# Rebalancing the tail of the pipeline: softmax normalisation and the FFN hidden residual of the last tiles move from GpSimd to VectorE

A Trainium2 kernel in raw Bass, reviewed for correctness before it was run.

## The reference

~~~python
import numpy as np
import jax
import jax.numpy as jnp
def _softmax(x, axis=-1):
    return jax.nn.softmax(x, axis=axis)
def _gelu(x):
    return jax.nn.gelu(x, approximate=True)
def _silu(x):
    return jax.nn.silu(x)
def _sigmoid(x):
    return jax.nn.sigmoid(x)
def _layernorm(x, axis=-1, eps=1e-05):
    m = jnp.mean(x, axis=axis, keepdims=True)
    v = jnp.var(x, axis=axis, keepdims=True)
    return (x - m) / jnp.sqrt(v + eps)
def _scatter_add(tgt, idx, src, axis=0):
    return tgt.at[idx].add(src)
def _segment_sum(src, seg, n):
    return jax.ops.segment_sum(src, seg, n)
kernel_name = 'mk_decoder_postln_d1_seqx_r4_73246c'
def setup_inputs(seed: int=0):
    np.random.seed(seed)
    _w = jnp.asarray
    def _rec_inputs():
        import jax
        import jax.numpy as jnp
        _rk = jax.random.key(seed)
        x = -0.0003929 + 0.9999 * jax.random.normal(jax.random.fold_in(_rk, 1), (4, 1024, 256), jnp.float32)
        _lenS = 1024 - jax.random.randint(jax.random.fold_in(_rk, 7), (4,), 0, max(1, 1024 // 4) + 1, jnp.int32)
        _lenS2 = 77 - jax.random.randint(jax.random.fold_in(_rk, 8), (4,), 0, max(1, 77 // 4) + 1, jnp.int32)
        _ctx_1024P = jax.random.normal(jax.random.fold_in(_rk, 11), (4, 16, 256), jnp.float32)
        _ctx_1024c = jax.random.dirichlet(jax.random.fold_in(_rk, 511), 0.3 * jnp.ones((16,), jnp.float32), (4, 77))
        _ctx_1024t = jnp.einsum('bsk,bkd->bsd', _ctx_1024c, _ctx_1024P)
        _ctx_1024t = _ctx_1024t * jax.lax.rsqrt(jnp.mean(jnp.square(_ctx_1024t)) + 1e-12) * 0.953939
        ctx_1024 = -0.000514642 + 1.00011 * (_ctx_1024t + 0.3 * jax.random.normal(jax.random.fold_in(_rk, 611), (4, 77, 256), jnp.float32))
        _validS = jnp.arange(1024)[None, :] < _lenS[:, None]
        _validS2 = jnp.arange(77)[None, :] < _lenS2[:, None]
        _causal = jnp.tril(jnp.ones((1024, 1024), dtype=bool))
        mask_BxS2_bk0 = jnp.logical_not(jnp.broadcast_to(_validS2[:, :], (4, 77)))
        return (x, ctx_1024, mask_BxS2_bk0)
    x, ctx_1024, mask_BxS2_bk0 = _rec_inputs()
    def _L0_attn_setup():
        import jax, jax.numpy as jnp
        import numpy as np
        H_HEADS = 16
        STATE_N = 64
        def _mamba2_forward(inp, W_logA, b_logA, W_XBC, b_XBC, W_gate, b_gate, W_out, b_out):
            B, T, D = inp.shape
            H, N = (H_HEADS, STATE_N)
            ch = D // H
            x = inp.reshape(B, T, H, ch)
            logA = jnp.einsum('hoc,bthc->btho', W_logA, x)[..., 0] + b_logA[:, 0]
            XBC = jax.nn.silu(jnp.einsum('hoc,bthc->btho', W_XBC, x) + b_XBC)
            X = XBC[..., :ch]
            Bm = XBC[..., ch:ch + N]
            Cm = XBC[..., ch + N:]
            cum = jnp.cumsum(jnp.swapaxes(logA, 1, 2), axis=-1)
            diff = cum[..., :, None] - cum[..., None, :]
            causal = jnp.tril(jnp.ones((T, T), dtype=bool))
            A_ss = jnp.where(causal, jnp.exp(jnp.where(causal, diff, 0.0)), 0.0)
            G = jnp.einsum('bihn,bjhn->bhij', Cm, Bm)
            Y = jnp.einsum('bhij,bjhc->bihc', A_ss * G, X)
            gate = jnp.einsum('hoc,bthc->btho', W_gate, x) + b_gate
            Yg = (gate * Y).reshape(B, T, D)
            return Yg @ W_out.T + b_out
        key = jax.random.key(seed)
        ks = jax.random.split(key, 9)
        B, T, D = (2, 256, 256)
        H, ch, N = (H_HEADS, D // H_HEADS, STATE_N)
        inp = jax.random.normal(ks[0], (B, T, D), dtype=jnp.float32)
        W_logA = jax.random.normal(ks[1], (H, 1, ch), dtype=jnp.float32) * 0.01
        b_logA = jnp.full((H, 1), -0.05, dtype=jnp.float32)
        W_XBC = jax.random.normal(ks[3], (H, ch + 2 * N, ch), dtype=jnp.float32) * (1.0 / np.sqrt(ch))
        b_XBC = jax.random.normal(ks[4], (H, ch + 2 * N), dtype=jnp.float32) * 0.02
        W_gate = jax.random.normal(ks[5], (H, ch, ch), dtype=jnp.float32) * (1.0 / np.sqrt(ch))
        b_gate = jax.random.normal(ks[6], (H, ch), dtype=jnp.float32) * 0.02
        W_out = jax.random.normal(ks[7], (D, D), dtype=jnp.float32) * (1.0 / np.sqrt(D))
        b_out = jax.random.normal(ks[8], (D,), dtype=jnp.float32) * 0.02
        return {'inp': inp, 'W_logA': W_logA, 'b_logA': b_logA, 'W_XBC': W_XBC, 'b_XBC': b_XBC, 'W_gate': W_gate, 'b_gate': b_gate, 'W_out': W_out, 'b_out': b_out}
    _L0_attn_all = _L0_attn_setup()
    _L0_attn_in = {k: v for k, v in _L0_attn_all.items() if k in ('W_logA', 'b_logA', 'W_XBC', 'b_XBC', 'W_gate', 'b_gate', 'W_out', 'b_out')}
    del _L0_attn_all
    def _L0_xattn_setup():
        import jax, jax.numpy as jnp
        import numpy as np
        DIM = 256
        HEADS = 16
        HEAD_DIM = DIM // HEADS
        B, N, S = (4, 1024, 128)
        key = jax.random.key(seed)
        ks = jax.random.split(key, 9)
        scale = DIM ** (-0.5)
        return {'x': jax.random.normal(ks[0], (B, N, DIM), dtype=jnp.float32), 'context': jax.random.normal(ks[1], (B, S, DIM), dtype=jnp.float32), 'context_mask': jax.random.uniform(ks[2], (B, S)) < 0.2, 'q_w': jax.random.normal(ks[3], (DIM, DIM), dtype=jnp.float32) * scale, 'q_b': jnp.zeros((DIM,), dtype=jnp.float32), 'kv_w': jax.random.normal(ks[4], (DIM, 2 * DIM), dtype=jnp.float32) * scale, 'kv_b': jnp.zeros((2 * DIM,), dtype=jnp.float32), 'proj_w': jax.random.normal(ks[5], (DIM, DIM), dtype=jnp.float32) * scale, 'proj_b': jnp.zeros((DIM,), dtype=jnp.float32)}
    _L0_xattn_all = _L0_xattn_setup()
    _L0_xattn_in = {k: v for k, v in _L0_xattn_all.items() if k in ('q_w', 'q_b', 'kv_w', 'kv_b', 'proj_w', 'proj_b')}
    del _L0_xattn_all
    def _L0_ffn_setup():
        import jax, jax.numpy as jnp
        import numpy as np
        HIDDEN = 256
        INTER = 1024
        key = jax.random.key(seed)
        k1, k2, k3, k4, k5 = jax.random.split(key, 5)
        hidden_states = jax.random.normal(k1, (4, 512, HIDDEN), dtype=jnp.float32)
        W1 = jax.random.normal(k2, (HIDDEN, INTER), dtype=jnp.float32) * (1.0 / np.sqrt(HIDDEN))
        b1 = jax.random.normal(k3, (INTER,), dtype=jnp.float32) * 0.02
        W2 = jax.random.normal(k4, (INTER, HIDDEN), dtype=jnp.float32) * (1.0 / np.sqrt(INTER))
        b2 = jax.random.normal(k5, (HIDDEN,), dtype=jnp.float32) * 0.02
        return {'hidden_states': hidden_states, 'W1': W1, 'b1': b1, 'W2': W2, 'b2': b2}
    _L0_ffn_all = _L0_ffn_setup()
    _L0_ffn_in = {k: v for k, v in _L0_ffn_all.items() if k in ('W1', 'b1', 'W2', 'b2')}
    del _L0_ffn_all
    return {'x': x, 'ctx_1024': ctx_1024, 'mask_BxS2_bk0': mask_BxS2_bk0, 'L0_attn_W_logA': _L0_attn_in['W_logA'], 'L0_attn_b_logA': _L0_attn_in['b_logA'], 'L0_attn_W_XBC': _L0_attn_in['W_XBC'], 'L0_attn_b_XBC': _L0_attn_in['b_XBC'], 'L0_attn_W_gate': _L0_attn_in['W_gate'], 'L0_attn_b_gate': _L0_attn_in['b_gate'], 'L0_attn_W_out': _L0_attn_in['W_out'], 'L0_attn_b_out': _L0_attn_in['b_out'], 'L0_xattn_q_w': _L0_xattn_in['q_w'], 'L0_xattn_q_b': _L0_xattn_in['q_b'], 'L0_xattn_kv_w': _L0_xattn_in['kv_w'], 'L0_xattn_kv_b': _L0_xattn_in['kv_b'], 'L0_xattn_proj_w': _L0_xattn_in['proj_w'], 'L0_xattn_proj_b': _L0_xattn_in['proj_b'], 'L0_ffn_W1': _L0_ffn_in['W1'], 'L0_ffn_b1': _L0_ffn_in['b1'], 'L0_ffn_W2': _L0_ffn_in['W2'], 'L0_ffn_b2': _L0_ffn_in['b2']}
def reference(x, ctx_1024, mask_BxS2_bk0, L0_attn_W_logA, L0_attn_b_logA, L0_attn_W_XBC, L0_attn_b_XBC, L0_attn_W_gate, L0_attn_b_gate, L0_attn_W_out, L0_attn_b_out, L0_xattn_q_w, L0_xattn_q_b, L0_xattn_kv_w, L0_xattn_kv_b, L0_xattn_proj_w, L0_xattn_proj_b, L0_ffn_W1, L0_ffn_b1, L0_ffn_W2, L0_ffn_b2):
    import jax
    import jax.numpy as jnp
    def _L0_attn_ref(inp, W_logA, b_logA, W_XBC, b_XBC, W_gate, b_gate, W_out, b_out):
        import jax, jax.numpy as jnp
        import numpy as np
        H_HEADS = 16
        STATE_N = 64
        def _mamba2_forward(inp, W_logA, b_logA, W_XBC, b_XBC, W_gate, b_gate, W_out, b_out):
            B, T, D = inp.shape
            H, N = (H_HEADS, STATE_N)
            ch = D // H
            x = inp.reshape(B, T, H, ch)
            logA = jnp.einsum('hoc,bthc->btho', W_logA, x)[..., 0] + b_logA[:, 0]
            XBC = jax.nn.silu(jnp.einsum('hoc,bthc->btho', W_XBC, x) + b_XBC)
            X = XBC[..., :ch]
            Bm = XBC[..., ch:ch + N]
            Cm = XBC[..., ch + N:]
            cum = jnp.cumsum(jnp.swapaxes(logA, 1, 2), axis=-1)
            diff = cum[..., :, None] - cum[..., None, :]
            causal = jnp.tril(jnp.ones((T, T), dtype=bool))
            A_ss = jnp.where(causal, jnp.exp(jnp.where(causal, diff, 0.0)), 0.0)
            G = jnp.einsum('bihn,bjhn->bhij', Cm, Bm)
            Y = jnp.einsum('bhij,bjhc->bihc', A_ss * G, X)
            gate = jnp.einsum('hoc,bthc->btho', W_gate, x) + b_gate
            Yg = (gate * Y).reshape(B, T, D)
            return Yg @ W_out.T + b_out
        return _mamba2_forward(inp, W_logA, b_logA, W_XBC, b_XBC, W_gate, b_gate, W_out, b_out)
    def _L0_xattn_ref(x, context, context_mask, q_w, q_b, kv_w, kv_b, proj_w, proj_b):
        import jax, jax.numpy as jnp
        import numpy as np
        DIM = 256
        HEADS = 16
        HEAD_DIM = DIM // HEADS
        B, N, S = (4, 1024, 128)
        b, n, c = x.shape
        s = context.shape[1]
        h, d = (HEADS, HEAD_DIM)
        scale = d ** (-0.5)
        q = (x @ q_w + q_b).reshape(b, n, h, d)
        kv = (context @ kv_w + kv_b).reshape(b, s, 2, h, d)
        k = kv[:, :, 0]
        v = kv[:, :, 1]
        attn = jnp.einsum('bnhd,bshd->bhns', q, k) * scale
        attn = jnp.where(context_mask[:, None, None, :], -jnp.inf, attn)
        attn = jax.nn.softmax(attn, axis=-1)
        out = jnp.einsum('bhns,bshd->bnhd', attn, v).reshape(b, n, c)
        return out @ proj_w + proj_b
    def _L0_ffn_ref(hidden_states, W1, b1, W2, b2):
        import jax, jax.numpy as jnp
        import numpy as np
        HIDDEN = 256
        INTER = 1024
        h = jax.nn.relu(jnp.einsum('bsh,hi->bsi', hidden_states, W1) + b1)
        return jnp.einsum('bsi,ih->bsh', h, W2) + b2
    x = _layernorm(x + _L0_attn_ref(x, L0_attn_W_logA, L0_attn_b_logA, L0_attn_W_XBC, L0_attn_b_XBC, L0_attn_W_gate, L0_attn_b_gate, L0_attn_W_out, L0_attn_b_out), axis=-1)
    x = _layernorm(x + _L0_xattn_ref(x, ctx_1024, mask_BxS2_bk0, L0_xattn_q_w, L0_xattn_q_b, L0_xattn_kv_w, L0_xattn_kv_b, L0_xattn_proj_w, L0_xattn_proj_b), axis=-1)
    x = _layernorm(x + _L0_ffn_ref(x, L0_ffn_W1, L0_ffn_b1, L0_ffn_W2, L0_ffn_b2), axis=-1)
    return x
_drawn_inputs = setup_inputs
def setup_inputs(seed=0):
    import zlib
    import numpy as np
    out = dict(_drawn_inputs(seed))
    spreads = {'L0_attn_b_logA': (-0.05000000074505806, 0.2),
     'L0_xattn_q_b': (0.0, 0.428),
     'L0_xattn_kv_b': (0.0, 0.1),
     'L0_xattn_proj_b': (0.0, 0.1)}
    factors = {'L0_attn_b_gate': 3.478, 'L0_attn_b_out': 58.526, 'L0_ffn_b1': 4.927, 'L0_ffn_b2': 3.525}
    for name, (base, spread) in spreads.items():
        noise = np.random.default_rng([zlib.crc32(name.encode()), seed]).standard_normal(out[name].shape)
        drawn = base * np.exp(spread * noise) if base else spread * noise
        out[name] = jnp.asarray(drawn.astype(out[name].dtype))
    for name, factor in factors.items():
        out[name] = (out[name] * factor).astype(out[name].dtype)
    return out
~~~

## The kernel before

This version passed the check below.

Parts that the change does not touch are left out, as marked.

~~~python
from contextlib import ExitStack
import numpy as np
import concourse.bass as bass
from concourse import mybir
F = mybir.dt.float32
R = mybir.dt.float32r
U8 = mybir.dt.uint8
ALU = mybir.AluOpType
ACT = mybir.ActivationFunctionType
AX = mybir.AxisListType.X
B, T, D, H, CH, NS, S = 4, 1024, 256, 16, 16, 64, 77
NT = B * T // 128
GT = 2
NG = NT // GT
TPB = T // 128
WT = 162
NEG = -1.0e30
EPS = 1e-5
SCALE = 0.25
HS = 8 * S
NBLK = 10
HP = 640
GW = 128 * GT
DMA = 16
KD = 10
SLOTS = range(-2, NT + 9)
# ... lines 27 to 34 left out
PV = list(pv_blocks())
# ... lines 36 to 41 left out
VP = list(v_blocks())
VC = -(-len(VP) // 4)
def is_tile(n):
    return 0 <= n < NT
def is_group(g):
    return 0 <= g < NG
def is_turned(n):
    return 0 <= n < NT - GT
def is_last(n):
    return NT - GT <= n < NT
def first(n):
# ... lines 53 to 80 left out
def build(nc, a, out):
    ctx = ExitStack()
    with ctx:
        def sb(name, shape, dt=F):
            return ctx.enter_context(nc.sbuf_tensor(name, shape, dt))
        def sem(name):
            return ctx.enter_context(nc.semaphore("s_" + name))
        d1 = nc.dram_tensor("turn_x1", (2, 4, 32, 4, 64), F, kind="Internal").ap()
        d2 = nc.dram_tensor("turn_x2", (2, 4, 32, 4, 64), F, kind="Internal").ap()
        d3 = nc.dram_tensor("turn_p", (2, 4, 32, 4, 320), F, kind="Internal").ap()
        psum = [ctx.enter_context(nc.psum_tensor(f"bank{i}", [128, 512], F)) for i in range(8)]
# ... lines 92 to 116 left out
        DL = sb("DL", [128, 2, 128], R)
        RB = sb("RB", [128, 2, 512], R)
        E = sb("E", [128, 4, 2, 4, 128])
# ... lines 120 to 122 left out
        ST = sb("ST", [128, 2, 128])
# ... lines 124 to 129 left out
        P = sb("P", [128, 2, HP])
        TP = sb("TP", [128, 4, NBLK, 32])
        PT = sb("PT", [128, 4, NBLK, 32])
# ... lines 133 to 140 left out
        mx = sb("mx", [128, 2, 16])
        rc = sb("rc", [128, 2, 16])
        st = sb("st", [128, 3, 2, 10])
        wbc = wbg[:, 0:4, :].rearrange("p (h k) m -> p h k m", h=2)
# ... lines 145 to 180 left out
        q_mm, q_T = sem("q_mm"), sem("q_T")
        s_mm, s_max, s_sub, p_exp, p_sum, p_rcp, p_norm = (
            sem("s_mm"), sem("s_max"), sem("s_sub"), sem("p_exp"), sem("p_sum"), sem("p_rcp"), sem("p_norm"))
        x2_put, p_put = (sem("x2_put0"), sem("x2_put1")), (sem("p_put0"), sem("p_put1"))
        p_zero, p_flip, pT, pv_mm, o_T, proj_mm = (
# ... lines 186 to 196 left out
        def _(eng):
# ... lines 198 to 218 left out
            def bc(g, kind):
                if not is_group(g):
                    return
                k = 2 * g + kind
# ... lines 223 to 250 left out
            def ecum(n):
                if not is_tile(n) or first(n):
                    return
                bk = b_ec[n] = banks.take(pe, ec_exp, not_first(n))
# ... lines 255 to 297 left out
            def inter(n):
                if not is_tile(n) or first(n):
                    return
                g = n // GT
# ... lines 302 to 309 left out
            def state_in(n):
                if not is_tile(n) or final(n):
                    return
                bk = b_state[n] = banks.take(pe, state, not_final(n))
# ... lines 314 to 321 left out
            def state_turn(n):
                if not is_tile(n) or final(n):
                    return
                bk = b_sT[n] = banks.take(pe, state_T, 2 * not_final(n))
# ... lines 326 to 339 left out
            def x1_turn(n):
                if not is_last(n):
                    return
                bk = b_turn["x1", n] = banks.take(pe, x1T, DMA * (n + 1))
# ... lines 344 to 348 left out
            def p_turn(n):
                if not is_last(n):
                    return
                for c in range(3):
                    b_turn["p", n, c] = banks.take(pe, pT, DMA * (n + 1))
                for m in range(NBLK):
                    pe.wait_ge(p_norm, 4 * n + 2 * (m // 5) + 2)
                    i = eng.transpose(b_turn["p", n, m // 4][:, 128 * (m % 4):128 * (m % 4) + 128],
                                      P[:, m // 5, 128 * (m % 5):128 * (m % 5) + 128], ident)
                    if m % 4 == 3 or m == NBLK - 1:
                        i.then_inc(p_turned, 1)
            def x2_turn(n):
                if not is_last(n):
                    return
                bk = b_turn["x2", n] = banks.take(pe, x2T, DMA * (n + 1))
# ... lines 364 to 377 left out
            def score(n):
# ... lines 379 to 383 left out
                for q in range(4):
                    eng.matmul(b_s[n, q][:, 0:4 * S], onesr[32 * q:32 * q + 1, :], mr[32 * q:32 * q + 1, n // TPB, :].unsqueeze(1).to_broadcast([1, 2, 2 * S]),
                               start=True, stop=False)
                pe.wait_ge(k_diag, 4)
# ... lines 388 to 414 left out
            def ffn1(g, ms):
                if not is_group(g):
                    return
                pe.wait_ge(w_lo, 2)
# ... lines 419 to 436 left out
            def warm(k):
                bk = banks.take(pe, warm_mm, k + 1)
                pe.wait_ge(ones, 1)
                for _ in range(8):
                    i = eng.matmul(bk[:, 0:512], onesr[:, :], onesr[:, :].unsqueeze(1).to_broadcast([128, 4, 128]),
                                   start=True, stop=True)
                i.then_inc(warm_mm, 1)
# ... lines 444 to 511 left out
        def _(eng):
# ... lines 513 to 533 left out
            def bc(g, kind):
                if not is_group(g):
                    return
                k, dst = 2 * g + kind, (Cc if kind else Bc)
# ... lines 538 to 553 left out
            def ecum(n):
                if not is_tile(n) or first(n):
                    return
                act.wait_ge(y_dec, not_first(n - 2))
# ... lines 558 to 571 left out
            def state_turn(n):
                if not is_tile(n) or final(n):
                    return
                act.wait_ge(s_zero, 1)
# ... lines 576 to 581 left out
            def x1_turn(n):
                if not is_last(n):
                    return
                act.wait_ge(q_mm, n)
# ... lines 586 to 588 left out
            def p_turn(n):
                if not is_last(n):
                    return
                act.wait_ge(pv_mm, n)
# ... lines 593 to 598 left out
            def x2_turn(n):
                if not is_last(n):
                    return
                act.wait_ge(u_lo, n)
# ... lines 603 to 632 left out
            def hidden(g, ms):
                if not is_group(g):
                    return
                act.wait_ge(w_lo, 4)
# ... lines 637 to 664 left out
        def _(eng):
            dve = Waits(eng)
            def start():
# ... lines 668 to 672 left out
                eng.scalar_tensor_tensor(out=tokb[:, :], in0=tokb[:, :].bitcast(F), scalar=negb, in1=tokraw,
                                         op0=ALU.mult, op1=ALU.add).then_inc(tokb_lo, 1)
                eng.memset(Xt[:, :, :, :], 0.0).then_inc(x_zero, 1)
            def start_rows():
# ... lines 677 to 680 left out
            def start_mask():
                eng.memset(P[:, 1, HS:HP], 0.0).then_inc(p_zero, 1)
                eng.memset(one_s, 1.0).then_inc(kv_one, 1)
                dve.wait_ge(ld_kv, 3 * DMA)
                eng.tensor_scalar(valid[:, :], mcol[:, :], -1.0, 1.0, ALU.mult, ALU.add).then_inc(kv_valid, 1)
                for b in range(B):
                    eng.tensor_scalar(mr[:, b, :].rearrange("p (h s) -> p h s", s=S),
                                      mrow[:, b * S:(b + 1) * S].unsqueeze(1).to_broadcast([128, 2, S]), NEG, None,
                                      ALU.mult).then_inc(mask_row, 1)
            def keys():
                bk = b_kv["n"]
                dve.wait_ge(n_valid, 1)
                eng.reciprocal(nval[:, :], bk[0:S, 0:B]).then_inc(v_norm, 1)
                dve.wait_ge(v_norm, 1)
                eng.tensor_tensor(nval[:, :], bk[0:S, 0:B], nval[:, :], ALU.mult).then_inc(v_norm, 1)
                dve.wait_ge(v_norm, 2)
                eng.tensor_tensor(valid[:, :], valid[:, :], nval[:, :], ALU.mult).then_inc(v_norm, 1)
                for m in range(2):
                    dve.wait_ge(k_mm, m + 1)
                    for r in range(2):
                        eng.tensor_scalar(kbd[:, :, m, r, :], b_kv["k", m][:, 0:B * S].rearrange("p (b s) -> p b s", s=S),
                                          kbc[:, m:m + 1], par[:, r:r + 1], ALU.add, ALU.mult).then_inc(k_diag, 1)
            def values():
                for b in range(B):
                    dve.wait_ge(v_mm, b + 1)
                    eng.tensor_tensor(vt[:, b, :, :], b_kv["v", b][0:S, 0:256].rearrange("p (h c) -> p h c", c=16),
                                      bv.rearrange("p (h c) -> p h c", c=16), ALU.add).then_inc(v_bias, 1)
                dve.wait_ge(v_norm, 3)
                for b in range(B):
                    dve.wait_ge(v_bias, b + 1)
                    eng.tensor_scalar(vt[:, b, :, :], vt[:, b, :, :], valid[:, b:b + 1], None,
                                      ALU.mult).then_inc(v_ready, 1)
            def log_a(n):
                if not is_tile(n):
                    return
                dve.wait_ge(ld_cmat, DMA)
                dve.wait_ge(cum_mm, n)
                for q in range(4):
                    v = b_tok[n, q][:, 0:2 * WT].rearrange("p (a c) -> p a c", c=WT)
                    to = la.rearrange("p (a r k) -> p a r k", a=2, r=2)[:, :, :, q:q + 5:4]
                    dve.wait_ge(tok_silu, 4 * n + q + 1)
                    eng.tensor_copy(to, v[:, :, 160:162].unsqueeze(3).to_broadcast([128, 2, 2, 2])).then_inc(la_cp, 1)
            def cum_rest(n):
                if not is_tile(n):
                    return
                dve.wait_ge(ld_cst, DMA)
                dve.wait_ge(cum_hi, n + 1)
                eng.scalar_tensor_tensor(out=DL[:, n % 2, :], in0=DL[:, n % 2, :].bitcast(F), scalar=negl,
                                         in1=b_cum[n][:, 0:128], op0=ALU.mult, op1=ALU.add).then_inc(cum_lo, 1)
            def a_times_g(n, u):
                if not is_tile(n):
                    return
                h = 2 * n + u
                for r in range(2):
                    dve.wait_ge(g_mm, 2 * h + r + 1)
                    dve.wait_ge(causal, 2 * h + r + 1)
                    eng.tensor_tensor(E[:, h % 4, r, :, :], b_g[n, u, r][:, :].rearrange("p (h t) -> p h t", h=4),
                                      E[:, h % 4, r, :, :], ALU.mult).then_inc(ag, 1)
            def y_decay(n):
                if not is_tile(n) or first(n):
                    return
                dve.wait_ge(wout_mm, n - 1)
                dve.wait_ge(ec_exp, not_first(n))
                dve.wait_ge(inter_mm, not_first(n))
                eng.tensor_tensor(yT[:, n % 2, :], b_inter[n][:, 0:256], ec[:, n % 2, :], ALU.mult).then_inc(y_dec, 1)
            def y_out(n):
                if not is_tile(n):
                    return
                yt = yT[:, n % 2, :]
                dve.wait_ge(y_mm, n + 1)
                if first(n):
                    dve.wait_ge(wout_mm, n - 1)
                    eng.tensor_copy(yt, b_y[n][:, 0:256]).then_inc(y_sum, 1)
                else:
                    dve.wait_ge(y_dec, not_first(n))
                    eng.tensor_tensor(yt, b_y[n][:, 0:256], yt, ALU.add).then_inc(y_sum, 1)
                dve.wait_ge(ld_cst, DMA)
                dve.wait_ge(gate_mm, n + 1)
                dve.wait_ge(y_sum, n + 1)
                for h in range(2):
                    c = slice(128 * h, 128 * h + 128)
                    i = eng.scalar_tensor_tensor(out=yT[:, n % 2, c], in0=b_gate[n][:, c], scalar=gbc[:, h:h + 1],
                                                 in1=yT[:, n % 2, c], op0=ALU.add, op1=ALU.mult)
                i.then_inc(y_gate, 1)
            def state_add(n):
                if not is_tile(n) or final(n):
                    return
                bk = b_state[n]
                dve.wait_ge(sT_mm, not_final(n - 1))
                dve.wait_ge(state_mm, not_final(n))
                if first(n):
                    eng.tensor_copy(ST[:, :, :], halves(bk[:, 0:256])).then_inc(state, 1)
                else:
                    dve.wait_ge(ec_exp, not_first(n))
                    for m in range(2):
                        i = eng.scalar_tensor_tensor(
                            out=ST[:, m, :], in0=ST[:, m, :], scalar=ec[:, n % 2, 128 * m + 127:128 * m + 128],
                            in1=bk[:, 128 * m:128 * m + 128], op0=ALU.mult, op1=ALU.add)
                    i.then_inc(state, 1)
            def norm_stats(k, n, bk, resid, r):
                s_ = st[:, k, n % 2, :]
                dve.wait_ge(ln_out[k], n - 1)
                eng.tensor_tensor(r, bk[:, 0:256], resid, ALU.add).then_inc(ln_add[k], 1)
                dve.wait_ge(ln_add[k], n + 1)
                eng.bn_stats(s_[:, 0:6], r).then_inc(ln_stats[k], 1)
                dve.wait_ge(ln_stats[k], n + 1)
                eng.bn_aggr(s_[:, 6:8], s_[:, 0:6]).then_inc(ln_aggr[k], 1)
            def norm_out(k, n, r):
                s_ = st[:, k, n % 2, :]
                dve.wait_ge(ln_rstd[k], n + 1)
                eng.tensor_scalar(r, r, s_[:, 6:7], s_[:, 9:10], ALU.subtract, ALU.mult).then_inc(ln_out[k], 1)
            def ln1_stats(n):
                if not is_tile(n):
                    return
                dve.wait_ge(x2_put[n % 2], 4 * DMA * (n // 2 - 1))
                dve.wait_ge(x_bias, n + 1)
                dve.wait_ge(wout_mm, n + 1)
                norm_stats(0, n, b_wout[n], xr[:, n % 2, :], x1[:, n % 4, :])
            def ln1_out(n):
                if is_tile(n):
                    norm_out(0, n, x1[:, n % 4, :])
            def x1_blocks(n):
                if not is_turned(n):
                    return
                dve.wait_ge(ln_out[0], n + 1)
                eng.transpose(xr[:, n % 2, :].rearrange("p (j a b) -> p a j b", j=4, a=2),
                              x1[:, n % 4, :].rearrange("p (a j b) -> p a j b", j=4, a=2)).then_inc(x1_flip, 1)
            def ln2_stats(n):
                if not is_tile(n):
                    return
                dve.wait_ge(ln_add[2], n - 4)
                dve.wait_ge(x1b, n + 1)
                dve.wait_ge(proj_mm, n + 1)
                norm_stats(1, n, b_proj[n], x1[:, n % 4, :], x2[:, n % 5, :])
            def ln2_out(n):
                if is_tile(n):
                    norm_out(1, n, x2[:, n % 5, :])
            def x2_blocks(n):
                if not is_turned(n):
                    return
                dve.wait_ge(ln_out[1], n + 1)
                eng.transpose(x1[:, n % 4, :].rearrange("p (j a b) -> p a j b", j=4, a=2),
                              x2[:, n % 5, :].rearrange("p (a j b) -> p a j b", j=4, a=2)).then_inc(x2_flip, 1)
            def ln3_stats(n):
                if not is_tile(n):
                    return
                dve.wait_ge(store[n % 2], DMA * (n // 2))
                dve.wait_ge(x2b, n + 1)
                dve.wait_ge(ffn2_mm, n + 1)
                norm_stats(2, n, b_ffn2[n], x2[:, n % 5, :], res[:, n % 2, :])
            def ln3_out(n):
                if is_tile(n):
                    norm_out(2, n, res[:, n % 2, :])
            def h_last(g, j):
                if g != NG - 1:
                    return
                dve.wait_ge(ffn2_mm, GT * g)
                dve.wait_ge(h_top, 4 * g + j + 1)
                eng.tensor_tensor(hl[:, 2 * j:2 * j + 2, :], hr[:, j % 2, :, :], hh[:, 2 * j:2 * j + 2, :].bitcast(F),
                                  ALU.subtract).then_inc(h_rest, 1)
            def u_last(n):
                if not is_last(n):
                    return
                k = slice(4 * (n % GT), 4 * (n % GT) + 4)
                dve.wait_ge(ffn1_mm, 8 * (n // GT))
                dve.wait_ge(u_hi, n + 1)
                eng.tensor_tensor(ul[:, k, :, :], xu[:, :, :, :], uh[:, k, :, :].bitcast(F),
                                  ALU.subtract).then_inc(u_lo, 1)
            def soft_sub(n, qs):
                if not is_tile(n):
                    return
                dve.wait_ge(v_bias, B)
                dve.wait_ge(p_flip, 2 * min(n, NT - GT))
                dve.wait_ge(p_turned, 3 * (n - NT + GT))
                for q in qs:
                    v = b_s[n, q][:, 0:4 * S].rearrange("p (h s) -> p h s", s=S)
                    m_ = mx[:, n % 2, 4 * q:4 * q + 4]
                    dve.wait_ge(s_mm, 4 * n + q + 1)
                    eng.tensor_reduce(m_, v, AX, ALU.max).then_inc(s_max, 1)
                    dve.wait_ge(s_max, 4 * n + q + 1)
                    eng.tensor_tensor(P[:, q // 2, 4 * S * (q % 2):4 * S * (q % 2) + 4 * S].rearrange("p (h s) -> p h s", s=S), v,
                                      m_.unsqueeze(2).to_broadcast([128, 4, S]), ALU.subtract).then_inc(s_sub, 1)
            def soft_sum(n):
                if not is_tile(n):
                    return
                dve.wait_ge(p_norm, 4 * (n - 1))
                dve.wait_ge(p_exp, n + 1)
                eng.tensor_reduce(rc[:, n % 2, :].rearrange("p (a h) -> p a h", a=2),
                                  P[:, :, 0:HS].rearrange("p a (h s) -> p a h s", s=S), AX,
                                  ALU.add).then_inc(p_sum, 1)
                dve.wait_ge(p_sum, n + 1)
                eng.reciprocal(rc[:, n % 2, :], rc[:, n % 2, :]).then_inc(p_rcp, 1)
            def p_blocks(n, u):
                if not is_turned(n):
                    return
                dve.wait_ge(p_zero, 1)
                dve.wait_ge(v_mm, B)
                if n:
                    dve.wait_ge(p_put[(n - 1) % 2], 4 * DMA * ((n - 1) // 2 + 1))
                dve.wait_ge(p_norm, 4 * n + 2 * u + 2)
                eng.transpose(TP[:, :, 5 * u:5 * u + 5, :].rearrange("p j m b -> p m j b"),
                              P[:, u, :].rearrange("p (m j b) -> p m j b", m=5, j=4)).then_inc(p_flip, 1)
            start()
            start_rows()
            for t in SLOTS:
                odd = t % 2
                log_a(t + 2)
                a_times_g(t, 0)
                y_decay(t)
                y_out(t - 1)
                p_blocks(t - 3, 1)
                if odd:
                    ln3_stats(t - 9)
                cum_rest(t + 2)
                ln1_stats(t - 1)
                if odd:
                    ln3_out(t - 9)
                ln1_out(t - 1)
                x1_blocks(t - 1)
                if t == 0:
                    start_mask()
                    keys()
                    values()
                ln2_stats(t - 4)
                soft_sub(t - 2, range(0, 2))
                soft_sub(t - 2, range(2, 4))
                a_times_g(t, 1)
                state_add(t)
                ln2_out(t - 4)
                x2_blocks(t - 4)
                soft_sum(t - 2)
                if odd:
                    ln3_stats(t - 8)
                    ln3_out(t - 8)
                p_blocks(t - 2, 0)
                u_last(t - 6)
                if not odd:
                    h_last((t - 8) // 2, 0)
                    h_last((t - 8) // 2, 1)
                    h_last((t - 8) // 2, 2)
                    h_last((t - 8) // 2, 3)
        @block.gpsimd
        def _(eng):
            pool = Waits(eng)
            def x_resid(n):
                if not is_tile(n):
                    return
                pool.wait_ge(ld_b, DMA)
                pool.wait_ge(ld_xr[n % 2], DMA * (n // 2 + 1))
                eng.tensor_tensor(xr[:, n % 2, :], xr[:, n % 2, :], bo, ALU.add).then_inc(x_bias, 1)
            def decay(n, u):
                if not is_tile(n):
                    return
                h = 2 * n + u
                pool.wait_ge(decay_exp, 2 * h + 2)
                if not final(n):
                    pool.wait_ge(tok_silu, 4 * n + 4)
                    pool.wait_ge(state_mm, not_final(n - 2))
                    eng.tensor_tensor(
                        Xd[:, n % 2, :].rearrange("p (q a r c) -> p q a r c", q=4, a=2, r=2)[:, :, u, :, :],
                        Xt[:, n % 4, :, :].rearrange("p (q a) (k c) -> p q a k c", a=2, c=16)[:, :, u, 0:3:2, :],
                        E[:, h % 4, :, :, 127].rearrange("p r q -> p q r").unsqueeze(3).to_broadcast([128, 4, 2, 16]),
                        ALU.mult).then_inc(xd, 1)
                for r in range(2):
                    eng.affine_select(out=E[:, h % 4, r, :, 0:127], in_=E[:, h % 4, r, :, 0:127], compare_op=ALU.is_ge,
                                      fill=0.0, base=0, pattern=[[0, 4], [1, 127]], channel_multiplier=-1).then_inc(causal, 1)
            def rstd(k, n):
                if not is_tile(n):
                    return
                s_ = st[:, k, n % 2, :]
                pool.wait_ge(ld_cst, DMA)
                pool.wait_ge(ln_aggr[k], n + 1)
                eng.tensor_scalar(s_[:, 8:9], s_[:, 7:8], EPS, None, ALU.add).then_inc(ln_eps[k], 1)
                pool.wait_ge(ln_eps[k], n + 1)
                eng.tensor_tensor(s_[:, 9:10], s_[:, 8:9], mhalf, ALU.pow).then_inc(ln_rstd[k], 1)
            def ln1_rstd(n):
                rstd(0, n)
            def ln2_rstd(n):
                rstd(1, n)
            def ln3_rstd(n):
                rstd(2, n)
            def x1_bias(n):
                if not is_tile(n):
                    return
                pool.wait_ge(x1_flip, n + 1)
                eng.tensor_tensor(x1[:, n % 4, :], x1[:, n % 4, :], bp, ALU.add).then_inc(x1b, 1)
            def x2_bias(n):
                if not is_tile(n):
                    return
                pool.wait_ge(x2_flip, n + 1)
                eng.tensor_tensor(x2[:, n % 5, :], x2[:, n % 5, :], b2, ALU.add).then_inc(x2b, 1)
            def soft_norm(n, js):
                if not is_tile(n):
                    return
                pool.wait_ge(p_rcp, n + 1)
                for j in js:
                    v = P[:, j // 2, 4 * S * (j % 2):4 * S * (j % 2) + 4 * S].rearrange("p (h s) -> p h s", s=S)
                    eng.tensor_tensor(v, v, rc[:, n % 2, 4 * j:4 * j + 4].unsqueeze(2).to_broadcast([128, 4, S]),
                                      ALU.mult).then_inc(p_norm, 1)
            def split_w(c):
                pool.wait_ge(ld_w1, DMA * (c + 1))
                dst = (w1h[:, c, :], w1l[:, c, :]) if c < 2 else (
                    w2h[:, 4 * c - 8:4 * c - 4, :].rearrange("p a b -> p (a b)"),
                    w2l[:, 4 * c - 8:4 * c - 4, :].rearrange("p a b -> p (a b)"))
                eng.tensor_copy(dst[0], wraw).then_inc(w_hi, 1)
                pool.wait_ge(w_hi, c + 1)
                eng.tensor_tensor(dst[1], wraw, dst[0].bitcast(F), ALU.subtract).then_inc(w_lo, 1)
            def h_hi(g, j):
                if not is_group(g):
                    return
                pool.wait_ge(ffn2_mm, GT * g)
                pool.wait_ge(relu, 8 * g + 2 * j + 2)
                eng.tensor_copy(hh[:, 2 * j:2 * j + 2, :], hr[:, j % 2, :, :]).then_inc(h_top, 1)
            def h_low(g, j):
                if not is_group(g) or g == NG - 1:
                    return
                pool.wait_ge(ffn2_mm, GT * g)
                pool.wait_ge(h_top, 4 * g + j + 1)
                eng.tensor_tensor(hl[:, 2 * j:2 * j + 2, :], hr[:, j % 2, :, :], hh[:, 2 * j:2 * j + 2, :].bitcast(F),
                                  ALU.subtract).then_inc(h_rest, 1)
            def u_rest(n):
                if not is_turned(n):
                    return
                k = slice(4 * (n % GT), 4 * (n % GT) + 4)
                pool.wait_ge(ffn1_mm, 8 * (n // GT))
                pool.wait_ge(u_hi, n + 1)
                eng.tensor_tensor(ul[:, k, :, :], xu[:, :, :, :], uh[:, k, :, :].bitcast(F),
                                  ALU.subtract).then_inc(u_lo, 1)
            eng.memset(St[:, :, :, :, :], 0.0).then_inc(s_zero, 1)
            eng.memset(vb[:, :, :, :, :], 0.0).then_inc(v_zero, 1)
            for t in SLOTS:
                odd = t % 2
                decay(t, 1)
                soft_norm(t - 3, range(2, 4))
                if not odd:
                    h_hi((t - 8) // 2, 0)
                    h_low((t - 8) // 2, 0)
                    h_hi((t - 8) // 2, 1)
                    h_low((t - 8) // 2, 1)
                if odd:
                    ln3_rstd(t - 9)
                ln1_rstd(t - 1)
                x_resid(t)
                decay(t + 1, 0)
                ln2_rstd(t - 4)
                if not odd:
                    h_hi((t - 8) // 2, 2)
                    h_low((t - 8) // 2, 2)
                    h_hi((t - 8) // 2, 3)
                    h_low((t - 8) // 2, 3)
                if t == 1:
                    split_w(0)
                if t == 2:
                    split_w(1)
                if t == 3:
                    split_w(2)
                if t == 4:
                    split_w(3)
                soft_norm(t - 2, range(0, 2))
                if odd:
                    ln3_rstd(t - 8)
                u_rest(t - 6)
                x1_bias(t - 1)
                x2_bias(t - 5)
        @block.sync
        def _(eng):
            sp = Waits(eng)
            def load_x(g):
                if not is_group(g) or g < 2:
                    return
                sp.wait_ge(tok_mm, 4 * GT * (g - 2))
                sp.wait_ge(gate_mm, GT * (g - 2))
                sp.wait_ge(bc_mm, 8 * (g - 2))
                eng.dma_start(xT[:, g % 3, :, :], a["xT"][:, :, GW * g:GW * g + GW]).then_inc(ld_x[g % 3], DMA)
            def start():
                eng.dma_start(wtok[:, :, :], a["wtok"]).then_inc(ld_tok, DMA)
                eng.dma_start(tokraw, a["tokb"]).then_inc(ld_tok, DMA)
                eng.dma_start(cmat[:, :], a["cmat"]).then_inc(ld_cmat, DMA)
                eng.dma_start(rbind, a["rbind"]).then_inc(ld_rb, DMA)
                eng.dma_start(wbg[:, :, :], a["wbg"]).then_inc(ld_wbg, DMA)
                eng.dma_start(xT[:, 1, :, :], a["xT"][:, :, GW:2 * GW]).then_inc(ld_x[1], DMA)
            def start_kv():
                eng.dma_start(kvw, a["kvw"]).then_inc(ld_kv, DMA)
                eng.dma_start(ctxbv, a["ctxbv"]).then_inc(ld_kv, DMA)
                eng.dma_start(mask[:, :], a["mask"]).then_inc(ld_kv, DMA)
            def start_weights():
                eng.dma_start(w3[:, :, :, :], a["w3"]).then_inc(ld_w, DMA)
                eng.dma_start(b3[:, :, :], a["b3"]).then_inc(ld_b, DMA)
            def load_w(c):
                sp.wait_ge(w_lo, c)
                src = a["w1"][:, c, :] if c < 2 else a["w2"][:, 4 * c - 8:4 * c - 4, :].rearrange("p a b -> p (a b)")
                eng.dma_start(wraw, src).then_inc(ld_w1, DMA)
            def stack_v(c):
                sp.wait_ge(v_zero, 1)
                sp.wait_ge(v_ready, B)
                for j, m, h, r0, r1 in VP[VC * c:VC * c + VC]:
                    eng.dma_start(vb[r0 - 128 * m:r1 - 128 * m, j, :, :, 16 * (h % 2):16 * (h % 2) + 16],
                                  vt[r0 - S * h:r1 - S * h, :, h:h + 9:8, :]).then_inc(v_stack, DMA)
            def load_resid(n):
                if not is_tile(n):
                    return
                sp.wait_ge(x1_put[n % 2], 4 * DMA * (n // 2))
                eng.dma_start(xr[:, n % 2, :], a["x"][128 * n:128 * n + 128, :]).then_inc(ld_xr[n % 2], DMA)
            def rows(n):
                if not is_tile(n):
                    return
                sp.wait_ge(rb_init, 2)
                sp.wait_ge(diff_mm, 4 * (n - 1))
                sp.wait_ge(cum_lo, n + 1)
                for k in range(4):
                    eng.dma_start(RB[32 * k + 8:32 * k + 10, n % 2, :].rearrange("p (h t) -> p h t", h=4).bitcast(F),
                                  DL[32 * k:32 * k + 8, n % 2, :].bitcast(F)).then_inc(cum_rows[n % 2], DMA)
            def put_x1(n):
                if not is_turned(n):
                    return
                sp.wait_ge(x1T, DMA * (n - 1))
                sp.wait_ge(x1_flip, n + 1)
                for i in range(4):
                    eng.dma_start(d1[n % 2, :, :, i, :].rearrange("j a c -> a j c"),
                                  xr[32 * i:32 * i + 32, n % 2, :].rearrange("p (j c) -> p j c", j=4)).then_inc(x1_put[n % 2], DMA)
            def get_x1(n):
                if not is_turned(n):
                    return
                sp.wait_ge(q_mm, n)
                sp.wait_ge(x1_put[n % 2], 4 * DMA * (n // 2 + 1))
                eng.dma_start(tT[:, :, :, :].rearrange("p i h b -> p (i h b)"),
                              d1[n % 2].rearrange("j a i c -> (j a) (i c)")).then_inc(x1T, DMA)
            def put_x2(n):
                if not is_turned(n):
                    return
                sp.wait_ge(x2T, DMA * (n - 1))
                sp.wait_ge(x2_flip, n + 1)
                for i in range(4):
                    eng.dma_start(d2[n % 2, :, :, i, :].rearrange("j a c -> a j c"),
                                  x1[32 * i:32 * i + 32, n % 4, :].rearrange("p (j c) -> p j c", j=4)).then_inc(x2_put[n % 2], DMA)
            def get_x2(n):
                if not is_turned(n):
                    return
                sp.wait_ge(u_lo, n)
                sp.wait_ge(x2_put[n % 2], 4 * DMA * (n // 2 + 1))
                eng.dma_start(xu[:, :, :, :].rearrange("p i h b -> p (i h b)"),
                              d2[n % 2].rearrange("j a i c -> (j a) (i c)")).then_inc(x2T, DMA)
            def put_p(n):
                if not is_turned(n):
                    return
                sp.wait_ge(pT, DMA * (n - 1))
                sp.wait_ge(p_flip, 2 * n + 2)
                for i in range(4):
                    eng.dma_start(d3[n % 2, :, :, i, :].rearrange("j a c -> a j c"),
                                  TP[32 * i:32 * i + 32, :, :, :].rearrange("p j m b -> p j (m b)")).then_inc(p_put[n % 2], DMA)
            def get_p(n):
                if not is_turned(n):
                    return
                sp.wait_ge(v_mm, B)
                sp.wait_ge(pv_mm, n)
                sp.wait_ge(p_put[n % 2], 4 * DMA * (n // 2 + 1))
                eng.dma_start(PT[:, :, :, :].rearrange("p i m b -> p (i m b)"),
                              d3[n % 2].rearrange("j a i c -> (j a) (i c)")).then_inc(pT, DMA)
            def store_out(n):
                if not is_tile(n):
# ... lines 1141 to 1176 left out
def kernel(x, ctx_1024, mask_BxS2_bk0, L0_attn_W_logA, L0_attn_b_logA, L0_attn_W_XBC, L0_attn_b_XBC,
# ... lines 1178 to 1183 left out
    A = np.asarray
# ... lines 1185 to 1253 left out
    for name, v in arrays.items():
        v = np.ascontiguousarray(v)
        maps[f"in_{name}"] = v
        aps[name] = nc.dram_tensor(f"in_{name}", v.shape, mybir.dt.from_np(v.dtype), kind="ExternalInput").ap()
    out = nc.dram_tensor("out_0", (B * T, D), F, kind="ExternalOutput").ap()
# ... lines 1259 to 1262 left out
~~~

## The change

At the end of the pipeline VectorE runs out of per-tile work while GpSimd still carries the softmax scaling and the low halves of the FFN hidden activations. The change gives the softmax normalisation of the last two tiles (30 and 31) to VectorE through a new `n_last`, placed directly after `soft_sum`. It also widens `h_last`, so that VectorE forms `hl` for the last two groups (14 and 15) instead of only the last. GpSimd's `soft_norm` and `h_low` stop where VectorE takes over, and the semaphore totals stay the same.

~~~diff
--- before.py
+++ after.py
@@ -831,14 +831,22 @@
             def ln3_out(n):
                 if is_tile(n):
                     norm_out(2, n, res[:, n % 2, :])
             def h_last(g, j):
-                if g != NG - 1:
+                if not NG - 2 <= g < NG:
                     return
                 dve.wait_ge(ffn2_mm, GT * g)
                 dve.wait_ge(h_top, 4 * g + j + 1)
                 eng.tensor_tensor(hl[:, 2 * j:2 * j + 2, :], hr[:, j % 2, :, :], hh[:, 2 * j:2 * j + 2, :].bitcast(F),
                                   ALU.subtract).then_inc(h_rest, 1)
+            def n_last(n, js):
+                if not is_last(n):
+                    return
+                dve.wait_ge(p_rcp, n + 1)
+                for j in js:
+                    v = P[:, j // 2, 4 * S * (j % 2):4 * S * (j % 2) + 4 * S].rearrange("p (h s) -> p h s", s=S)
+                    eng.tensor_tensor(v, v, rc[:, n % 2, 4 * j:4 * j + 4].unsqueeze(2).to_broadcast([128, 4, S]),
+                                      ALU.mult).then_inc(p_norm, 1)
             def u_last(n):
                 if not is_last(n):
                     return
                 k = slice(4 * (n % GT), 4 * (n % GT) + 4)
@@ -908,8 +916,10 @@
                 state_add(t)
                 ln2_out(t - 4)
                 x2_blocks(t - 4)
                 soft_sum(t - 2)
+                n_last(t - 2, range(0, 2))
+                n_last(t - 2, range(2, 4))
                 if odd:
                     ln3_stats(t - 8)
                     ln3_out(t - 8)
                 p_blocks(t - 2, 0)
@@ -969,9 +979,9 @@
                     return
                 pool.wait_ge(x2_flip, n + 1)
                 eng.tensor_tensor(x2[:, n % 5, :], x2[:, n % 5, :], b2, ALU.add).then_inc(x2b, 1)
             def soft_norm(n, js):
-                if not is_tile(n):
+                if not is_turned(n):
                     return
                 pool.wait_ge(p_rcp, n + 1)
                 for j in js:
                     v = P[:, j // 2, 4 * S * (j % 2):4 * S * (j % 2) + 4 * S].rearrange("p (h s) -> p h s", s=S)
@@ -991,9 +1001,9 @@
                 pool.wait_ge(ffn2_mm, GT * g)
                 pool.wait_ge(relu, 8 * g + 2 * j + 2)
                 eng.tensor_copy(hh[:, 2 * j:2 * j + 2, :], hr[:, j % 2, :, :]).then_inc(h_top, 1)
             def h_low(g, j):
-                if not is_group(g) or g == NG - 1:
+                if not 0 <= g < NG - 2:
                     return
                 pool.wait_ge(ffn2_mm, GT * g)
                 pool.wait_ge(h_top, 4 * g + j + 1)
                 eng.tensor_tensor(hl[:, 2 * j:2 * j + 2, :], hr[:, j % 2, :, :], hh[:, 2 * j:2 * j + 2, :].bitcast(F),
~~~

## The check

The check is the build for the chip, then a run in the instruction-level simulator with its race detector on. The run must end, and the outputs must be finite and agree with the reference within bounds. The ways it can end:

A. it passes
B. a data race: two accesses to the same memory (SBUF, PSUM or DRAM) that nothing orders, a PSUM bank conflict among them
C. a semaphore race: a wait that different increments can meet, or an increment or clear that is not ordered with a wait and can change what the wait sees
D. deadlock or hang: instructions wait on each other for ever, whether the build finds the cycle, the simulator stops, or the run times out
E. NaN or inf turns up in an output or on the way
F. wrong values: finite, but they differ from the reference by more than the check allows
G. a read of memory that was never written or still holds another tile's data, or an access out of bounds
H. the build refuses the kernel: no space, an operand or instruction that the hardware rules do not allow, or a check of the builder such as low-precision accumulation
I. the chip stops the program with an error

## The review, before the run

Constants: NT=32, GT=2, NG=16. `is_turned` is n<30 and `is_last` is n in {30, 31}. Slots run from -2 to 40.

**p_norm, now raised by two engines.** GpSimd gives 4×30=120 and VectorE gives 121 to 128. VectorE's first increment is `n_last(30)` in slot 32. Earlier in that slot `p_blocks(29, 1)` waits for `4*29+2+2 = 120`, so every GpSimd increment is in before VectorE adds one. PE's `p_turn` waits for 122/124 and 126/128, which match j=0,1 and then j=2,3. Safe.

**P.** `soft_sum(n)` has already waited `p_exp`, and the reciprocal waited `p_sum`, so the in-place multiply follows both ACT's write and the reduction's read. `soft_sub(31)` waits `p_turned` 3, which is `p_turn(30)` complete. That depends on `n_last(30)` one slot earlier, so there is no cycle. Safe.

**rc.** `n_last` waits `p_rcp` n+1, although the reciprocal is on the same engine. The Trainium skill's VectorE page says such a read needs a semaphore. `soft_sum(31)` rewrites the slot of tile 29, covered by p_norm ≥ 120. Safe.

**h_rest, also with two producers.** GpSimd gives 56 for groups 0 to 13, then VectorE gives 57 to 64. `h_last(14, 0)` waits `ffn2_mm` 28. Group 13's second product needs all of group 13's `hl`, so increment 56 precedes 57. Safe.

**hl, hh, hr.** Overwriting `hl` is covered by `ffn2_mm`. `hh` and `hr` are covered by `h_top` 4g+j+1, which GpSimd raises only after waiting `relu`. Safe as data.

**Shapes and dtypes.** The moved expressions are the old ones with another engine. All operands are in SBUF and start at partition 0. Numerics are unchanged.

**Program order on VectorE, the place that deserves least trust.** Group 14 falls in slot t=36. In that slot VectorE runs `u_last(t - 6)`, which is `u_last(30)`, and only then `h_last(14, 0..3)`. `u_last(30)` waits `ffn1_mm` 8*15=120 and `u_hi` 31.

`hr` holds only two pairs (`hr[:, j % 2, :, :]`). ACT therefore cannot write group 14's j=2 pair until j=0 has been consumed, which is h_rest ≥ 57. That increment now comes from `h_last(14, 0)`, behind `u_last(30)`.

`u_hi` 31 should also come from ACT. The high half of tile 30 overwrites group 14's slot of `uh`, so it has to follow all eight of group 14's `ffn1` results. If ACT issues `hidden(14, ...)` in full before that copy, the cycle closes:

- ACT `hidden(14, m=4)` waits for h_rest 57.
- VectorE `h_last(14, 0)` sits behind `u_last(30)`.
- `u_last(30)` waits for u_hi 31.
- u_hi 31 sits behind `hidden(14, m=4..7)` on ACT.

The old code avoided this because GpSimd's `h_low(14, j)` ran independently of VectorE. GpSimd's own order also puts `h_low` for j=0..3 ahead of `u_rest(t - 6)`, the reverse of VectorE's order. Group 15 was harmless on VectorE: its `h_last` is in slot 38, after both `u_last` calls, and its `ffn1` needs `u_last(31)` anyway.

ACT's loop is not shown. The escape is that it issues the copy for tile 30 before the second half of `hidden(14)`, with enough free PSUM banks for PE to finish all eight `ffn1` results first. The copy's dependence on all eight makes the order "hidden, then copy" the natural one, and it agrees with GpSimd's order. No shown line closes this suspicion.

**Other waits.** `ln3_stats(28)` is in slot 37, after `h_last(14)`, so that direction is safe. `h_last(15)` waits `ffn2_mm` 30, as before.

A 0.35, B 0.03, C 0.03, D 0.55, E 0.01, F 0.01, G 0.01, H 0.01, I 0.00

Forecast: D

## The result

The version deadlocked.

~~~text
DeadlockException: Deadlock detected!
simulate(): machine quiescent with 52 timeline(s) still parked — deadlock:
  core 0 I-11876: parked on SemWait { wait: SyncWait { sync_type: semaphore, id: 196, ant_name: Some("s_u_hi"), wait_mode: sem_ge_imm, wait_value: Some(31), wait_reg: None }, receive_overhead_ns: 7 }
  core 0 I-11878: parked on DeviceAcquire { device: Engine { engine: DVE, component: WAIT_STAGE }, role: OTHER, parts: DeviceParts { mask: 65535, mode: 0 } }
  core 0 I-11880: parked on DeviceAcquire { device: Engine { engine: DVE, component: WAIT_STAGE }, role: OTHER, parts: DeviceParts { mask: 65535, mode: 0 } }
  core 0 I-11882: parked on DeviceAcquire { device: Engine { engine: DVE, component: WAIT_STAGE }, role: OTHER, parts: DeviceParts { mask: 65535, mode: 0 } }
  core 0 I-11884: parked on DeviceAcquire { device: Engine { engine: DVE, component: WAIT_STAGE }, role: OTHER, parts: DeviceParts { mask: 65535, mode: 0 } }
  core 0 I-11887: parked on DeviceAcquire { device: Engine { engine: DVE, component: WAIT_STAGE }, role: OTHER, parts: DeviceParts { mask: 65535, mode: 0 } }
  core 0 I-13285: parked on SemWait { wait: SyncWait { sync_type: semaphore, id: 200, ant_name: Some("s_relu"), wait_mode: sem_ge_imm, wait_value: Some(118), wait_reg: None }, receive_overhead_ns: 35 }
  core 0 I-13287: parked on DeviceAcquire { device: Engine { engine: Pool, component: WAIT_STAGE }, role: OTHER, parts: DeviceParts { mask: 65535, mode: 0 } }
  core 0 I-13289: parked on DeviceAcquire { device: Engine { engine: Pool, component: WAIT_STAGE }, role: OTHER, parts: DeviceParts { mask: 65535, mode: 0 } }
  core 0 I-13291: parked on DeviceAcquire { device: Engine { engine: Pool, component: WAIT_STAGE }, role: OTHER, parts: DeviceParts { mask: 65535, mode: 0 } }
  core 0 I-13293: parked on DeviceAcquire { device: Engine { engine: Pool, component: WAIT_STAGE }, role: OTHER, parts: DeviceParts { mask: 65535, mode: 0 } }
  core 0 I-13295: parked on DeviceAcquire { device: Engine { engine: Pool, component: WAIT_STAGE }, role: OTHER, parts: DeviceParts { mask: 65535, mode: 0 } }
  core 0 I-13297: parked on DeviceAcquire { device: Engine { engine: Pool, component: WAIT_STAGE }, role: OTHER, parts: DeviceParts { mask: 65535, mode: 0 } }
  core 0 I-13299: parked on DeviceAcquire { device: Engine { engine: Pool, component: WAIT_STAGE }, role: OTHER, parts: DeviceParts { mask: 65535, mode: 0 } }
[cut]
~~~

## The repair

A later version passed the same check. Against the failing version:

~~~diff
--- before.py
+++ after.py
@@ -917,24 +917,24 @@
                 ln2_out(t - 4)
                 x2_blocks(t - 4)
                 soft_sum(t - 2)
                 n_last(t - 2, range(0, 2))
                 n_last(t - 2, range(2, 4))
                 if odd:
                     ln3_stats(t - 8)
                     ln3_out(t - 8)
                 p_blocks(t - 2, 0)
-                u_last(t - 6)
                 if not odd:
                     h_last((t - 8) // 2, 0)
                     h_last((t - 8) // 2, 1)
                     h_last((t - 8) // 2, 2)
                     h_last((t - 8) // 2, 3)
+                u_last(t - 6)
         @block.gpsimd
         def _(eng):
             pool = Waits(eng)
             def x_resid(n):
                 if not is_tile(n):
                     return
                 pool.wait_ge(ld_b, DMA)
                 pool.wait_ge(ld_xr[n % 2], DMA * (n // 2 + 1))
                 eng.tensor_tensor(xr[:, n % 2, :], xr[:, n % 2, :], bo, ALU.add).then_inc(x_bias, 1)
~~~

## Which parts matter

Each of these was run through the same check:

- only the part of the repair at lines 926 to 926 (from `u_last(t - 6)`) of the failing version: deadlocked, as before
- only the part of the repair at lines 932 to 932 (from `@block.gpsimd`) of the failing version: deadlocked, as before

## Why

**Code order on VectorE.** In slot t=36, `t - 6` is 30 and `(t - 8) // 2` is 14. The loop issues `u_last(t - 6)` first and then `h_last((t - 8) // 2, 0)` to `h_last((t - 8) // 2, 3)`. So `u_last(30)` stands ahead of all four products of group 14, and VectorE runs in order. Before the change the guard `if g != NG - 1:` made `h_last(14, ...)` return at once. The new guard `if not NG - 2 <= g < NG:` lets it run, and `if not 0 <= g < NG - 2:` removes group 14 from GpSimd's `h_low`.

**Code order on GpSimd.** In the same slot `h_hi` for j=0 and j=1 precedes `h_hi` for j=2.

**Who waits.**
- VectorE stops on `s_u_hi` with `wait_value: Some(31)`. That is `dve.wait_ge(u_hi, n + 1)` at n=30, in `u_last(30)`. Other instructions are parked behind it on DVE's `WAIT_STAGE`, and the next products in code order are `h_last(14, 0..3)`.
- GpSimd stops on `s_relu` at 118. `8 * g + 2 * j + 2 = 118` gives g=14, j=2. It has passed the wait for 116 (j=1), so `relu` stands at 116 or 117: the first half of group 14's hidden activations is done and the second half is stuck.

**The cycle.** `hr[:, j % 2, :, :]` has two pairs, so j=2 reuses the pair of j=0. It must not be overwritten before the subtraction for j=0 has read it, which is `h_rest` 57. That increment now comes from `h_last(14, 0)`, behind `u_last(30)`. `u_last(30)` needs `u_hi` 31. The copy that raises it overwrites `uh` at the slot of tile 28, which group 14's `ffn1` matmuls read, so the copy has to follow them and, by inference, stands behind the stuck second half of `hidden(14, ...)`. Each of the two waits for the other. In the old code `h_low(14, 0)` ran on GpSimd straight after `h_hi(14, 0)`, free of VectorE's wait.

**The repair.** It moves `u_last(t - 6)` below the four `h_last` calls. `h_last(14, 0)` then waits only for `ffn2_mm` 28 and `h_top` 57, neither of which needs `u_last(30)`. The remaining products follow, the hidden pass ends, and `u_hi` 31 can be raised. This cures the order rather than silencing the check. Slot 36 is the only one in which the relative order matters: in slot 37 no `h_last` runs, and in slot 38 `u_last(32)` returns.

**The part runs.** The move is one edit in two halves. Adding the later call alone leaves `u_last(30)` ahead of `h_last(14, 0)`, so the same cycle stands; it deadlocked. Deleting the early call alone leaves no `u_last` at all, so `u_lo` stays at 30 and `act.wait_ge(u_lo, n)` in `x2_turn(31)` cannot be met; it deadlocked too. The tool text of those two runs is not shown, so their reasons are read from the code.

`n_last`, the narrowed `soft_norm` and the narrowed `h_low` all remain in the passing version. The softmax part of the change has nothing to do with the failure.

**Not settled.** The tool text is cut before any ScalarE or TensorE entry. ScalarE's wait on `h_rest` and the place of the `u_hi` copy are therefore inferred from the two parked values, the two-pair buffer and the repair that worked.

## On a chip

It would hang on a chip as well: the waits form a cycle, no engine can raise the semaphore the other needs, and the run would end in a timeout. This rests on the order of the waits in the code, ScalarE's part of it by inference, and on the Trainium skill's page on debugging hangs, which names an unsatisfiable set of semaphore waits as a cause; it was not run on a chip.

## The review in hindsight

The forecast was right, and the value it named, `u_hi` 31, is the one in the tool text. The deciding step was to write out VectorE's slot 36 and find `u_last(30)` ahead of `h_last(14, 0..3)`. It then followed `h_rest` 57 back through the two pairs of `hr`. Comparing this with GpSimd's order, where `h_low` precedes `u_rest(t - 6)`, showed that VectorE's loop issues the two kinds of job in the reverse order.

It left the ScalarE order as an open condition, which was fair, since that loop is left out above. It did not work out the second visible wait, `h_hi(14, 2)` on `relu` 118, though the shown code gives its value: `8 * 14 + 2 * 2 + 2`. That wait hangs off the cycle and is not a link of it, since `h_last(14, 0)` needs only `h_top` 57, which GpSimd has already raised. That would have added GpSimd's side of the picture without changing the answer.

## What to carry to other kernels

When work moves from one in-order engine to another, equal semaphore totals are not enough: list what now stands in front of the moved work in the new engine's program, trip by trip. For each wait in front of it, ask whether that semaphore can be raised without the moved work. A buffer with few slots, such as the two pairs of `hr`, can turn a late consumer into a stalled producer, and the stalled producer may hold the very increment the consumer's engine is waiting for.
